# Graph neural network over 3125 nodes and 53125 edges

A Trainium2 kernel in raw Bass, and a series of changes to it. Each change is traced through the code, then its result is given.

A setup phase sorts the 53125 edges by destination block on the chip, into `NG` = 232 groups of 256 edge slots, each group tied to one of the `NB` = 25 blocks of 128 nodes. Each later phase is a block in which every engine that takes part runs its own program: `node_matmul` projects node features with two slots per buffer, and the edge phases run `pipeline`, which peels eight steps in front of a hardware loop of eight steps per trip and eight or more behind it. In an edge phase GpSimd gathers rows into a ring of eight buffers, the tensor engine forms transposes, masked logits and segment sums in PSUM, the vector engine keeps the running maxima and `acc`, and the scalar engine evacuates PSUM, takes exponentials and stages gather indices in `idx`. Counting semaphores order all of this: `w(eng, s, g, back)` waits until the event `s` has occurred for group g - back, so each program works at its own offset from g.

## The inputs

The reference program's inputs, by name, type and shape:

~~~text
x: float32 [3125, 128]
src: int32 [53125]
dst: int32 [53125]
edge_attr_128: float32 [53125, 128]
edge_weight1: float32 [53125, 1]
L0_gnn_W0: float32 [128, 256]
L0_gnn_as0: float32 [4, 64]
L0_gnn_ad0: float32 [4, 64]
L0_gnn_b0: float32 [256]
L0_gnn_W1: float32 [256, 256]
L0_gnn_as1: float32 [4, 64]
L0_gnn_ad1: float32 [4, 64]
L0_gnn_b1: float32 [256]
L0_gnn_W2: float32 [256, 128]
L0_gnn_as2: float32 [1, 128]
L0_gnn_ad2: float32 [1, 128]
L0_gnn_b2: float32 [128]
L1_gnn_W0: float32 [128, 128]
L1_gnn_att_src0: float32 [4, 32]
L1_gnn_att_dst0: float32 [4, 32]
L1_gnn_b0: float32 [128]
L1_gnn_W1: float32 [128, 128]
L1_gnn_att_src1: float32 [4, 32]
L1_gnn_att_dst1: float32 [4, 32]
L1_gnn_b1: float32 [128]
L2_gnn_gamma: float32 [128]
L2_gnn_beta: float32 [128]
L2_gnn_Wt: float32 [256, 128]
L2_gnn_bt: float32 [128]
L2_gnn_Wq: float32 [128, 128]
L2_gnn_bq: float32 [128]
L2_gnn_Wk: float32 [128, 128]
L2_gnn_bk: float32 [128]
L2_gnn_Wv: float32 [128, 128]
L2_gnn_bv: float32 [128]
L3_gnn_W1: float32 [128, 128]
L3_gnn_b1: float32 [128]
L3_gnn_W2: float32 [128, 128]
L3_gnn_b2: float32 [128]
~~~

## The kernel

This version passes the check below. Parts that the changes do not touch are left out, as marked.

~~~python
import concourse.bass as bass
from concourse import mybir
from contextlib import ExitStack
f32 = mybir.dt.float32
bf16 = mybir.dt.bfloat16
i32 = mybir.dt.int32
u32 = mybir.dt.uint32
ALU = mybir.AluOpType
ACT = mybir.ActivationFunctionType
AX = mybir.AxisListType
ds = bass.ds
N = 3125
E = 53125
P = 128
NB = -(-N // P)
LASTN = N - (NB - 1) * P
D = 128
TG = 2
GE = TG * P
NG = (E + NB * (GE - 1)) // GE
NT = NG * TG
EC = -(-E // P)
EFULL = E // EC
EREST = E - EFULL * EC
UN = 8
IG = 4
NEG = -1.0e30
SLOPE = 0.2
EPS_SM = 1e-16
EPS_LN = 1e-5
PEEL = UN
# ... lines 32 to 37 left out
def rows(ap1d):
    return ap1d.partition_broadcast(P)
def g_in(g, ahead):
    return not isinstance(g, int) or 0 <= g + ahead < NG
def pipeline(nc, blk, eng, step, last, lo=0, hi=0):
    def blocks(first, at, count):
        if not count:
            return None
        _, values = nc.values_load_multi_w_load_instructions(
            blk[0:1, ds(first, count)], engines=[eng.engine], min_val=0, max_val=NB - 1,
            skip_runtime_bounds_check_because="the setup clamps the blocks to 0 .. NB - 1")
        return {at + i: x for i, x in enumerate(values)}
    def steps(first, count, loaded, at):
        for r in range(count):
            step(first + r, (at + r) % UN, lambda a, r=r: loaded[r + a])
    front = blocks(0, 0, UN + hi)
    steps(0, PEEL, front, 0)
    with eng.Fori(0, (NG - 2 * PEEL) // UN) as j:
        mid = blocks(j * UN + (PEEL + lo), lo, UN + hi - lo)
        steps(j * UN + PEEL, UN, mid, 0)
    back = blocks(NG - PEEL + lo, lo, PEEL - lo)
    steps(NG - PEEL, last - (NG - PEEL), back, 0)
def gnn(nc, T, out, stop=None):
    ctx = ExitStack()
    sb = lambda n, s, d=f32: ctx.enter_context(nc.sbuf_tensor(n, s, d))
    sem = lambda n: ctx.enter_context(nc.semaphore(n))
    with ctx:
# ... lines 65 to 77 left out
        X = sb("X", [P, NB, D])
        Y = sb("Y", [P, NB, 256])
        Z = sb("Z", [P, NB, 266])
        acc = sb("acc", [P, NB, 260])
        QK = sb("QK", [P, NB, D + 1])
        V = sb("V", [P, NB, 8])
        small = sb("small", [P, 4, NB * 4])
        WA = sb("WA", [P, 2, 264])
        WR = sb("WR", [P, 2, 256])
# ... lines 87 to 90 left out
        H = [sb(f"H{i}", [P, TG, 266]) for i in range(UN)]
        EV = [sb(f"EV{i}", [P, TG, D]) for i in range(UN)]
        idx = [sb(f"idx{i}", [P, 2, IG * TG], u32) for i in range(2)]
        O = [sb(f"O{i}", [P, TG, P]) for i in range(UN)]
        NE = [sb(f"NE{i}", [P, TG, P], bf16) for i in range(UN)]
        OT = [sb(f"OT{i}", [P, TG, P]) for i in range(UN)]
# ... lines 97 to 108 left out
        pb = lambda n, s: ctx.enter_context(nc.psum_tensor(n, s, f32))
# ... lines 110 to 118 left out
        def link(eng, ins):
            steps[0] += 1
            ins.then_inc(s_step, 1)
            eng.wait_ge(s_step, steps[0])
        def load(eng, dst, src):
            loads[0] += 16
            eng.dma_start(dst, src).then_inc(s_load, 16)
        def loaded(eng):
            eng.wait_ge(s_load, loads[0])
        def setup():
            with ExitStack() as c2:
                sb2 = lambda n, s, d=f32: c2.enter_context(nc.sbuf_tensor(n, s, d))
                free = {"Y": [Y[:, :, :].rearrange("p b c -> p (b c)"), 0], "acc": [acc[:, :, :].rearrange("p b c -> p (b c)"), 0]}
                def carve(cols, dt=f32, where="Y"):
                    flat, at = free[where]
                    free[where][1] += cols
# ... lines 135 to 147 left out
                SC = 8
                rslot = [sb2(f"rslot{i}", [P, SC, 4]) for i in range(2)]
                dslot = [sb2(f"dslot{i}", [P, SC], u32) for i in range(2)]
                sorted_e = nc.dram_tensor("sorted_e", [P * NT, 4], f32).ap()
# ... lines 152 to 159 left out
                with nc.Block() as block:
                    @block.gpsimd
                    def _(g):
# ... lines 163 to 170 left out
                        for t, name in ((dst_i, "dst"), (src_i, "src"), (w_in, "edge_weight1")):
                            flat = T[name].rearrange("a b -> (a b)") if name == "edge_weight1" else T[name]
                            g.dma_start(t[0:EFULL, :], flat[0:EFULL * EC].rearrange("(p c) -> p c", c=EC)).then_inc(s_in, 16)
                            g.dma_start(t[EFULL:EFULL + 1, 0:EREST],
                                        flat[EFULL * EC:E].rearrange("(p c) -> p c", c=EREST)).then_inc(s_in, 16)
                        own(g.memset(ones[:, :], 1.0))
                        own(g.memset(ident[:, :], 0.0))
# ... lines 178 to 199 left out
                        g.wait_ge(s_padded, 16)
                        def scatter(j, h, cols):
                            g.wait_ge(s_slot, j + 1)
                            g.sem_inc(s_pool, 1)
# ... lines 204 to 208 left out
                        NS = EC // SC
# ... lines 210 to 217 left out
                    def _(v):
# ... lines 219 to 229 left out
                        with v.Fori(0, NB) as b:
                            v.tensor_scalar(eq[:, :], kb[:, :], bid[:, ds(b, 1)], None, ALU.is_equal).then_inc(s_eq, 1)
                            v.wait_ge(s_eq, b + 1)
                            v.tensor_tensor_scan(cnt[:, :], one_c[:, :], eq[:, :], 0.0, ALU.mult, ALU.add).then_inc(s_cnt, 1)
                            v.wait_ge(s_cnt, b + 1)
                            v.tensor_scalar(tot[:, ds(b, 1)], cnt[:, EC - 1:EC], 1.0, None, ALU.mult).then_inc(s_tot, 1)
                            v.tensor_tensor(eq[:, :], eq[:, :], cnt[:, :], ALU.mult).then_inc(s_mul, 1)
                            v.wait_ge(s_mul, b + 1)
# ... lines 238 to 266 left out
                        def slots(j, h):
                            v.tensor_copy(rslot[h][:, :, :], rec[:, ds(j * SC, SC), :]).then_inc(s_mul, 1)
                            v.tensor_copy(dslot[h][:, :], dest[:, ds(j * SC, SC)]).then_inc(s_slot, 1)
                        for h in range(2):
                            slots(h, h)
# ... lines 272 to 286 left out
                    def _(pe):
                        pe.wait_ge(s_tot, NB)
                        pe.matmul(psG[:, 0:NB], tri[:, :], tot[:, :], start=True, stop=True)
                        pe.matmul(psG[:, 64:64 + NB], ones[:, :], tot[:, :], start=True, stop=True).then_inc(s_pre, 1)
# ... lines 291 to 294 left out
        def node_matmul(src, K, W, cols, dst, bias=None):
            kt = K // P
            B = nm_base[0]
            nm_base[0] += NB
            def blocks(eng, step):
                step(0, 0)
                step(1, 1)
                pairs = (NB - 4) // 2 + 1
                with eng.Fori(1, pairs) as j:
                    step(j * 2, 0)
                    step(j * 2 + 1, 1)
                for b in range(2 * pairs, NB):
                    step(b, b % 2)
            def is_block(b, ahead):
                return not isinstance(b, int) or b + ahead < NB
            def w(eng, s, b, back):
                if not (isinstance(b, int) and b < back):
                    eng.wait_ge(s, b + (B + 1 - back))
            flat = lambda ap: ap.rearrange("p a c -> p (a c)")
            with nc.Block() as block:
                @block.vector
                def _(v):
                    def stage(b, s):
                        w(v, nm_tr, b, 2)
                        x = flat(src[:, ds(b, 1), :])
                        v.tensor_tensor(xs[s][:, 0:K], x, x, ALU.max).then_inc(nm_in, 1)
                    def step(b, s):
                        if is_block(b, 2):
                            stage(b + 2, s)
                        w(v, nm_mm, b, 0)
                        y = flat(dst[:, ds(b, 1), 0:cols])
                        if bias is not None:
                            ins = v.tensor_tensor(y, psS[s][:, 0:cols], bias, ALU.add)
                        else:
                            ins = v.tensor_scalar(y, psS[s][:, 0:cols], 0.0, None, ALU.add)
                        ins.then_inc(nm_out, 1)
                    stage(0, 0)
                    stage(1, 1)
                    blocks(v, step)
                @block.tensor
                def _(pe):
                    def tr(b, s):
                        w(pe, nm_in, b, 0)
                        w(pe, nm_ev, b, 2)
                        for k in range(kt):
                            ins = pe.transpose(psM[s][:, k, 0:P], xs[s][:, k * P:(k + 1) * P], ident[:, :])
                        ins.then_inc(nm_tr, 1)
                    def mm(b, s):
                        w(pe, nm_ev, b, 0)
                        w(pe, nm_out, b, 2)
                        for k in range(kt):
                            ins = pe.matmul(psS[s][:, 0:cols], xT[s][:, k, :], W[:, k, 0:cols],
                                            start=(k == 0), stop=(k == kt - 1))
                        ins.then_inc(nm_mm, 1)
                    def step(b, s):
                        if is_block(b, 1):
                            tr(b + 1, 1 - s)
                        mm(b, s)
                    tr(0, 0)
                    blocks(pe, step)
                @block.scalar
                def _(a):
                    def step(b, s):
                        w(a, nm_tr, b, 0)
                        w(a, nm_mm, b, 2)
                        a.activation(xT[s][:, 0:kt, :], psM[s][:, 0:kt, 0:P], ACT.Copy).then_inc(nm_ev, 1)
                    blocks(a, step)
        s_half = sem("s_half")
        halves = [0]
        def vector_act_vector(before, act_step, after):
            halves[0] += 2
            mark = halves[0]
            with nc.Block() as block:
                @block.vector
                def _(v):
                    before(v)
                    v.nop().then_inc(s_half, 1)
                    if after:
                        v.wait_ge(s_half, mark)
                        after(v)
                @block.scalar
                def _(a):
                    a.wait_ge(s_half, mark - 1)
                    act_step(a).then_inc(s_half, 1)
        ne_ready, p1_done, ev_done, p2_done, gm_done, t_done, t2_done, mn_done, d_done, m_done = (
            sem(n) for n in ("not_dst_ready", "transposed", "evacuated", "masked_ready", "tile_max_ready", "max_plus_dst",
                             "leaky_max_ready", "new_max_ready", "max_step_ready", "max_stored"))
        p3_done, z1_done, z2_done, z3_done, ex_done, hx_done, sg_done, sc_done, as_done, ac_done = (
            sem(n) for n in ("dst_terms_ready", "logit_sum", "logit_leaky", "logit_shifted", "exp_ready", "weighted_ready",
                             "segsum_ready", "rescale_ready", "acc_rescaled", "acc_added"))
# ... lines 385 to 388 left out
        def counts(n_src):
            mine = {}
            landed = TG * n_src * 16
            GB = base["gathered"]
# ... lines 393 to 398 left out
            def w(eng, s, g, back=0, per=1):
                B = start(s, per)
                if isinstance(g, int) and g < back:
                    return
                eng.wait_ge(s, g * per + (B + (1 - back) * per))
# ... lines 404 to 410 left out
            return w, rows_in, start, marks
        def stage_indices(a, sources, j, half):
            for q, (table, indices, dst, width) in enumerate(sources):
                a.activation(idx[half][:, q, :], indices[:, ds(j * (IG * TG), IG * TG)], ACT.Copy).then_inc(idx_ready, 1)
        def stage_when_due(a, sources, g, s, ahead):
            if (s + ahead + 5) % IG == 0 and g_in(g, ahead + 5):
                first = g + (ahead + 5)
                for q, (table, indices, dst, width) in enumerate(sources):
                    a.activation(idx[(s + ahead + 5) // IG % 2][:, q, :], indices[:, ds(first * TG, IG * TG)],
                                 ACT.Copy).then_inc(idx_ready, 1)
        def gathers(block, sources, consumed, start, marks, weigh=None):
            n_src = len(sources)
            B, IB = start(consumed, 1), marks
            @block.gpsimd
            def _(g):
                def body(j, first):
                    for half in range(2):
                        jj = j * 2 + half
                        g.wait_ge(idx_ready, jj * n_src + (IB + n_src))
                        g.sem_inc(go, 1)
                        for r in range(IG):
                            if weigh and not (first and half * IG + r < UN - 1):
                                weigh(g, jj * IG + (r + 1 - UN), (half * IG + r + 1) % UN)
                            if not first:
                                g.wait_ge(consumed, jj * IG + (B + r + 1 - UN))
                                g.sem_inc(go, 1)
                            for t in range(TG):
                                for q, (table, indices, dst, width) in enumerate(sources):
                                    g.indirect_dma_start(
                                        out=dst[half * IG + r][:, t, 0:width], out_offset=None, in_=table,
                                        in_offset=bass.IndirectOffsetOnAxis(
                                            ap=idx[half][:, q, r * TG + t:r * TG + t + 1], axis=0)).then_inc(gathered[half * IG + r], 16)
                body(0, True)
                with g.Fori(1, NG // UN) as j:
                    body(j, False)
                if weigh:
                    for r in range(NG + 1 - UN, NG):
                        weigh(g, r, r % UN)
        def gat_edges(table, C, Hn):
            W1c = C + 1
            RW = Hn * W1c
            RT = RW + (3 * Hn + 1) // 2
# ... lines 453 to 456 left out
            AS = [[h[:, t, RW:RT].bitcast(bf16)[:, 0:3 * Hn] for t in range(TG)] for h in H]
            acc4 = lambda b: acc[:, ds(b, 1), 0:RW].rearrange("p a (h c) -> p (a h) c", h=Hn)
            Vb = lambda b: V[:, ds(b, 1), :].rearrange("p a c -> p (a c)")
            G = [psG[:, 16 * i:16 * i + 16].rearrange("p (t c) -> p t c", t=TG) for i in range(2)]
# ... lines 461 to 466 left out
            with nc.Block() as block:
# ... lines 468 to 470 left out
                def _(v):
# ... lines 472 to 474 left out
                    def tile_max(g, s):
                        w(v, p2_done, g)
                        w(v, t_done, g, 1)
                        v.tensor_reduce(gm[:, 0:Hn], psM[s % 2][:, :, 0:Hn * P].rearrange("p t (h e) -> p h t e", h=Hn),
                                        AX.XY, ALU.max).then_inc(gm_done, 1)
                    def step(g, s, block_of):
                        hot, top, logit, add = (g_in(g, a) for a in (2, 0, -1, -5))
                        k, k5 = (s - 1) % UN, (s - 5) % UN
# ... lines 483 to 493 left out
                        if logit:
                            w(v, z1_done, g - 1)
                            v.scalar_tensor_tensor(z[k][:, :, 0:Hn], z[k][:, :, 0:Hn], SLOPE, z[k][:, :, 0:Hn],
                                                   ALU.mult, ALU.max).then_inc(z2_done, 1)
                        if top:
                            w(v, t_done, g)
                            v.scalar_tensor_tensor(tm[:, 0:Hn], tm[:, 0:Hn], SLOPE, tm[:, 0:Hn], ALU.mult, ALU.max).then_inc(t2_done, 1)
                        if logit:
                            w(v, z2_done, g - 1)
# ... lines 503 to 511 left out
                        if top:
                            w(v, t2_done, g)
                            v.tensor_tensor(mn[:, 0:Hn], tm[:, 0:Hn], Vb(b)[:, 4:4 + Hn], ALU.max).then_inc(mn_done, 1)
                        if add:
                            w(v, sg_done, g - 5)
# ... lines 517 to 522 left out
                        if top:
                            w(v, mn_done, g)
                            v.tensor_tensor(dm[s][:, 0:Hn], Vb(b)[:, 4:4 + Hn], mn[:, 0:Hn], ALU.subtract).then_inc(d_done, 1)
                            w(v, d_done, g)
                            v.tensor_tensor(Vb(b)[:, 4:4 + Hn], mn[:, 0:Hn], mn[:, 0:Hn], ALU.max).then_inc(m_done, 1)
                        if g_in(g, 1):
                            tile_max(g + 1, (s + 1) % UN)
# ... lines 530 to 534 left out
                def _(pe):
                    def transposes(g, s):
                        w(pe, ne_ready, g)
                        rows_in(pe, g, s)
                        w(pe, ev_done, g, 1)
                        for t in range(TG):
                            pe.transpose(psTb[:, t * P:(t + 1) * P], NE[s][:, t, :], identb[:, :])
                        for t in range(TG):
                            ins = pe.matmul(psT[0:3 * Hn, (TG + t) * P:(TG + t + 1) * P], AS[s][t], identb[:, :],
                                            start=True, stop=True)
                        ins.then_inc(p1_done, 1)
                    def masked(g, s):
                        i = s % 2
                        w(pe, ev_done, g)
                        for t in range(TG):
                            pe.matmul(psM[i][:, t, 0:Hn * P].rearrange("p (h e) -> p h e", h=Hn), NE[s][:, t, :],
                                      bc(neg_ident[:, :], 1, Hn), start=True, stop=False)
                            for h in range(Hn):
                                ins = pe.matmul(psM[i][:, t, h * P:(h + 1) * P], sel[:, h, :], asT[s % 4][0:3 * Hn, t, :],
                                                start=False, stop=(h == Hn - 1))
                        ins.then_inc(p2_done, 1)
                    def dst_terms(g, s, b):
                        i = s % 2
                        w(pe, m_done, g)
                        for t in range(TG):
                            ins = pe.matmul(G[i][:, t, :], OT[s][:, t, :], Vb(b), start=True, stop=True)
                        ins.then_inc(p3_done, 1)
                    def segment_sum(g, s):
                        w(pe, hx_done, g)
                        w(pe, ac_done, g, 2)
                        for t in range(TG):
                            ins = pe.matmul(psS[s % 2][:, 0:RW], O[s][:, t, :], Hx[s % 4][:, t, 0:RW], start=(t == 0),
                                            stop=(t == TG - 1))
                        ins.then_inc(sg_done, 1)
                    def step(g, s, block_of):
                        if g_in(g, -1):
                            dst_terms(g - 1, (s - 1) % UN, block_of(-1))
                        if g_in(g, -5):
                            segment_sum(g - 5, (s - 5) % UN)
                        if g_in(g, 1):
                            masked(g + 1, (s + 1) % UN)
                        if g_in(g, 2):
                            transposes(g + 2, (s + 2) % UN)
                    transposes(0, 0)
                    transposes(1, 1)
                    masked(0, 0)
                    pipeline(nc, blk, pe, step, NG + 5, lo=-4)
                @block.scalar
                def _(a):
                    def evacuate(g, s):
                        w(a, ne_ready, g)
                        a.activation(O[s][:, :, :], NE[s][:, :, :], ACT.Identity, scale=-1.0, bias=ones[:, 0:1])
                        w(a, p1_done, g)
                        a.activation(OT[s][:, :, :], psTb[:, 0:TG * P].rearrange("p (t e) -> p t e", t=TG),
                                     ACT.Identity, scale=-1.0, bias=ones[:, 0:1])
                        a.activation(asT[s % 4][0:3 * Hn, :, :],
                                     psT[0:3 * Hn, TG * P:2 * TG * P].rearrange("p (t e) -> p t e", t=TG),
                                     ACT.Copy).then_inc(ev_done, 1)
                    def exps(g, s):
                        w(a, z3_done, g)
                        w(a, sg_done, g, 4)
                        a.activation(Hx4[s % 4][:, :, :, C], z[s][:, :, 0:Hn], ACT.Exp).then_inc(ex_done, 1)
                    def rescale(g, s):
                        w(a, d_done, g)
                        a.activation(sc[s][:, 0:Hn], dm[s][:, 0:Hn], ACT.Exp).then_inc(sc_done, 1)
                    def step(g, s, block_of):
                        if g_in(g, 2):
                            evacuate(g + 2, (s + 2) % UN)
                            stage_when_due(a, sources, g, s, 2)
                        if g_in(g, -1):
                            exps(g - 1, (s - 1) % UN)
                        if g_in(g, 0):
                            rescale(g, s)
                    stage_indices(a, sources, 0, 0)
                    stage_indices(a, sources, 1, 1)
                    evacuate(0, 0)
                    evacuate(1, 1)
                    pipeline(nc, blk, a, step, NG + 1)
        pj_done, gl_done, at1, at2, at_done = (sem(n) for n in (
            "projected", "gelu_ready", "dot_ready", "dot_bias_ready", "attn_ready"))
        def edge_attention(table, ev):
            w, rows_in, start, marks = counts(2)
            pE = [psM[0][:, i, 0:TG * D].rearrange("p (t c) -> p t c", t=TG) for i in range(2)]
            pQ = [psM[1][:, i, 0:TG * (D + 1)].rearrange("p (t c) -> p t c", t=TG) for i in range(2)]
            pA = [m[:, TG * D:2 * TG * D].rearrange("p (t c) -> p t c", t=TG) for m in psS]
            G = [psG[:, 16 * i:16 * i + TG] for i in range(2)]
            V0 = lambda b: V[:, ds(b, 1), 0:1].rearrange("p a c -> p (a c)")
            accb = lambda b: acc[:, ds(b, 1), 0:D + 1].rearrange("p a c -> p (a c)")
            with nc.Block() as block:
                sources = [(table[:, :], e_src, H, D), (ev, e_id, EV, D)]
                gathers(block, sources, pj_done, start, marks)
                @block.vector
                def _(v):
                    def not_dst(g, s):
                        v.tensor_tensor(NE[s][:, :, :], bc(iota_row[:, :], 1, TG), bc(e_ld[:, ds(g * TG, TG)], 2, P),
                                        ALU.not_equal).then_inc(ne_ready, 1)
                    def step(g, s, block_of):
                        s1, s2, s3, s5 = (s - 1) % UN, (s - 2) % UN, (s - 3) % UN, (s - 5) % UN
                        hot, dot, top, shift, wgt, add = (g_in(g, a) for a in (3, 0, -1, -2, -3, -5))
                        if dot:
                            w(v, gl_done, g)
                            for t in range(TG):
                                v.tensor_tensor_reduce(junk[:, t, :], Tt[s][:, t, :], pQ[s % 2][:, t, 0:D], 1.0, 0.0, ALU.mult,
                                                       ALU.add, accum_out=attn[s][:, t:t + 1]).then_inc(at1, 1)
                        if top:
                            b = block_of(-1)
                            w(v, p2_done, g - 1)
                            v.tensor_reduce(gm[:, 0:1], pA[s1 % 2], AX.XY, ALU.max).then_inc(gm_done, 1)
                        if dot:
                            w(v, at1, g, 0, TG)
                            v.tensor_tensor(attn[s][:, :], attn[s][:, :], pQ[s % 2][:, :, D], ALU.add).then_inc(at2, 1)
                        if shift:
                            w(v, p3_done, g - 2)
                            v.tensor_tensor(z[s2][:, :, 0], attn[s2][:, :], G[s2 % 2], ALU.subtract).then_inc(z3_done, 1)
                        if dot:
                            w(v, at2, g)
                            v.tensor_tensor(attn[s][:, :], attn[s][:, :], e_w[:, ds(g * TG, TG)], ALU.mult).then_inc(at_done, 1)
                        if top:
                            w(v, gm_done, g - 1)
                            v.tensor_tensor(mn[:, 0:1], gm[:, 0:1], V0(b), ALU.max).then_inc(mn_done, 1)
                        if top:
                            w(v, mn_done, g - 1)
                            v.tensor_tensor(dm[s1][:, 0:1], V0(b), mn[:, 0:1], ALU.subtract).then_inc(d_done, 1)
                        if add:
                            b5 = block_of(-5)
                            w(v, sc_done, g - 5)
                            w(v, sg_done, g - 5)
                            w(v, ac_done, g - 5, 1)
                            v.scalar_tensor_tensor(accb(b5), accb(b5), sc[s5][:, 0:1], psS[s5 % 2][:, 0:D + 1], ALU.mult,
                                                   ALU.add).then_inc(ac_done, 1)
                        if hot:
                            not_dst(g + 3, (s + 3) % UN)
                        if top:
                            w(v, d_done, g - 1)
                            v.tensor_tensor(V0(b), mn[:, 0:1], mn[:, 0:1], ALU.max).then_inc(m_done, 1)
                        if wgt:
                            w(v, ex_done, g - 3)
                            x = Hx[s3 % 4]
                            v.tensor_tensor(x[:, :, 0:D], Tt[s3][:, :, :], x[:, :, D:D + 1].to_broadcast([P, TG, D]),
                                            ALU.mult).then_inc(hx_done, 1)
                    for g in range(3):
                        not_dst(g, g)
                    pipeline(nc, blk, v, step, NG + 5, lo=-8)
                @block.tensor
                def _(pe):
                    def transposes(g, s):
                        w(pe, ne_ready, g)
                        rows_in(pe, g, s)
                        w(pe, ev_done, g, 1)
                        for t in range(TG):
                            pe.transpose(psTb[:, t * P:(t + 1) * P], NE[s][:, t, :], identb[:, :])
                        for t in range(TG):
                            ins = pe.transpose(psT[:, (TG + t) * P:(TG + t + 1) * P], EV[s][:, t, :], ident[:, :])
                        ins.then_inc(p1_done, 1)
# ... lines 689 to 699 left out
                    def masked(g, s):
                        i = s % 2
                        w(pe, at_done, g)
                        for t in range(TG):
                            pe.matmul(pA[i][:, t, :], NE[s][:, t, :], neg_ident[:, :], start=True, stop=False)
                            ins = pe.matmul(pA[i][:, t, :], attn[s][:, t:t + 1].to_broadcast([P, P]), ident[:, :],
                                            start=False, stop=True)
                        ins.then_inc(p2_done, 1)
                    def dst_max(g, s, b):
# ... lines 709 to 711 left out
                        ins.then_inc(p3_done, 1)
                    def segment_sum(g, s):
                        w(pe, hx_done, g)
                        for t in range(TG):
                            ins = pe.matmul(psS[s % 2][:, 0:D + 1], O[s][:, t, :], Hx[s % 4][:, t, 0:D + 1], start=(t == 0),
                                            stop=(t == TG - 1))
                        ins.then_inc(sg_done, 1)
                    def step(g, s, block_of):
                        if g_in(g, 2):
                            project(g + 2, (s + 2) % UN, block_of(2))
                        if g_in(g, 3):
                            transposes(g + 3, (s + 3) % UN)
                        if g_in(g, -4):
                            segment_sum(g - 4, (s - 4) % UN)
                        if g_in(g, 0):
                            masked(g, s)
                        if g_in(g, -1):
                            dst_max(g - 1, (s - 1) % UN, block_of(-1))
# ... lines 730 to 736 left out
                def _(a):
                    def evacuate(g, s):
                        w(a, ne_ready, g)
                        a.activation(O[s][:, :, :], NE[s][:, :, :], ACT.Identity, scale=-1.0, bias=ones[:, 0:1])
                        w(a, p1_done, g)
                        a.activation(OT[s][:, :, :], psTb[:, 0:TG * P].rearrange("p (t e) -> p t e", t=TG),
                                     ACT.Identity, scale=-1.0, bias=ones[:, 0:1])
                        a.activation(evT[s % 4][:, :, :], psT[:, TG * P:2 * TG * P].rearrange("p (t e) -> p t e", t=TG),
                                     ACT.Copy).then_inc(ev_done, 1)
                    def gelu(g, s):
                        w(a, pj_done, g)
                        a.activation(Tt[s][:, :, :], pE[s % 2], ACT.Gelu).then_inc(gl_done, 1)
                    def exps(g, s):
                        w(a, z3_done, g)
                        a.activation(Hx[s % 4][:, :, D], z[s][:, :, 0], ACT.Exp).then_inc(ex_done, 1)
                    def rescale(g, s):
                        w(a, d_done, g)
                        a.activation(sc[s][:, 0:1], dm[s][:, 0:1], ACT.Exp).then_inc(sc_done, 1)
                    def step(g, s, block_of):
                        if s % 2:
                            for back in (3, 2):
                                if g_in(g, -back):
                                    exps(g - back, (s - back) % UN)
                                    rescale(g - back, (s - back) % UN)
                            for ahead in (1, 2):
                                if g_in(g, ahead):
                                    gelu(g + ahead, (s + ahead) % UN)
                        if g_in(g, 3):
                            evacuate(g + 3, (s + 3) % UN)
                            stage_when_due(a, sources, g, s, 3)
                    stage_indices(a, sources, 0, 0)
                    stage_indices(a, sources, 1, 1)
                    for g in range(3):
                        evacuate(g, g)
                    for g in range(2):
                        gelu(g, g)
                    pipeline(nc, blk, a, step, NG + 2)
        def edge_sums(table):
            w, rows_in, start, marks = counts(1)
            accb = lambda b: acc[:, ds(b, 1), 0:D].rearrange("p a c -> p (a c)")
            with nc.Block() as block:
# ... lines 778 to 780 left out
                def _(v):
                    def onehot(g, s):
                        for t in range(TG):
                            ins = v.tensor_scalar(O[s][:, t, :], iota_row[:, :], e_ld[:, ds(g * TG + t, 1)], None, ALU.is_equal)
                        ins.then_inc(ne_ready, 1)
                    def accumulate(g, s, b):
                        w(v, ac_done, g, 1)
                        w(v, sg_done, g)
                        v.tensor_tensor(accb(b), accb(b), psS[s % 2][:, 0:D], ALU.add).then_inc(ac_done, 1)
                    def step(g, s, block_of):
                        if g_in(g, 2):
                            onehot(g + 2, (s + 2) % UN)
                        if g_in(g, -1):
                            accumulate(g - 1, (s - 1) % UN, block_of(-1))
                    onehot(0, 0)
                    onehot(1, 1)
                    pipeline(nc, blk, v, step, NG + 1, lo=-4)
                @block.tensor
                def _(pe):
                    def step(g, s, block_of):
                        w(pe, ne_ready, g)
                        rows_in(pe, g, s)
                        w(pe, ac_done, g, 2)
                        for t in range(TG):
                            ins = pe.matmul(psS[s % 2][:, 0:D], O[s][:, t, :], H[s][:, t, 0:D], start=(t == 0), stop=(t == TG - 1))
                        ins.then_inc(sg_done, 1)
                    pipeline(nc, blk, pe, step, NG)
                @block.scalar
                def _(a):
                    def step(g, s, block_of):
                        if g_in(g, 5) and (s + 5) % IG == 0:
                            w(a, sg_done, g)
                            a.sem_inc(go, 1)
                            stage_when_due(a, sources, g, s, 0)
                    stage_indices(a, sources, 0, 0)
                    stage_indices(a, sources, 1, 1)
                    pipeline(nc, blk, a, step, NG)
        def loads_of(pairs):
            with nc.Block() as block:
                @block.sync
                def _(sp):
                    for dst, src in pairs:
                        load(sp, dst, src)
                    loaded(sp)
        def vector_part(program):
            with nc.Block() as block:
                @block.vector
                def _(v):
                    program(v)
        def store_table(table, cols):
            with nc.Block() as block:
                @block.sync
                def _(sp):
                    load(sp, table.rearrange("(b p) c -> p b c", p=P), Z[:, :, 0:cols])
                    loaded(sp)
        def head_rows(ap, C, Hn):
            return ap[:, :, 0:Hn * (C + 1)].rearrange("p b (h c) -> p b h c", h=Hn)
        def denominators(v, den, Hn):
# ... lines 839 to 841 left out
            return r
        def row(i, cols):
            return bc(brow[:, i, 0:cols], 1, NB)
        def layernorm_into(src, dst, tmp, gamma=None, beta=None):
            mean, var = small[:, 1, 0:NB], small[:, 2, 0:NB]
            def before(v):
# ... lines 848 to 860 left out
        def gat_layer(name, src, K, W, a_s, a_d, b, C, Hn, own_edge=False):
            kt = K // P
            HC, RW = Hn * C, Hn * (C + 1)
            RT = RW + (3 * Hn + 1) // 2
            table = nc.dram_tensor(f"table_{name}", [NB * P, RT], f32).ap()
# ... lines 866 to 903 left out
            gat_edges(table, C, Hn)
        def heads_out(v, dst, C, Hn):
            a4 = head_rows(acc, C, Hn)
            r = denominators(v, a4[:, :, :, C], Hn)
            link(v, v.tensor_tensor(dst.rearrange("p b (h c) -> p b h c", h=Hn), a4[:, :, :, 0:C], bc(r, 3, C), ALU.mult))
            link(v, v.tensor_tensor(dst, dst, row(0, Hn * C), ALU.add))
        def elu_out():
            def before(v):
                heads_out(v, Y[:, :, :], 64, 4)
                link(v, v.tensor_scalar(Z[:, :, 0:256], Y[:, :, :], 0.0, None, ALU.min))
# ... lines 914 to 916 left out
            vector_act_vector(before, lambda a: a.activation(Z[:, :, 0:256], Z[:, :, 0:256], ACT.Exp), after)
        def add_norm(src):
            vector_part(lambda v: link(v, v.tensor_tensor(X[:, :, :], X[:, :, :], src, ALU.add)))
            layernorm_into(X[:, :, :], X[:, :, :], Z[:, :, 0:D])
        def transposed_weight(dst):
            halves[0] += 1
            mark = halves[0]
            with nc.Block() as block:
                @block.tensor
                def _(pe):
                    pe.transpose(psS[0][:, 0:P], WR[:, 0, 0:D], ident[:, :]).then_inc(s_half, 1)
                @block.vector
                def _(v):
                    v.wait_ge(s_half, mark)
                    link(v, v.tensor_copy(dst, psS[0][:, 0:P]))
        Yl, Yr = Y[:, :, 0:D], Y[:, :, D:2 * D]
        def finish(src):
            with nc.Block() as block:
                @block.sync
                def _(sp):
                    load(sp, out[0:(NB - 1) * P, :].rearrange("(b p) c -> p b c", p=P), src[:, 0:NB - 1, :])
                    load(sp, out[(NB - 1) * P:N, :], src[0:LASTN, NB - 1, :])
                    loaded(sp)
# ... lines 940 to 953 left out
        vector_part(lambda v: heads_out(v, Yl, 128, 1))
        add_norm(Yl)
        if stop == "l0":
            return finish(X)
        gat_layer("l1a", X[:, :, :], D, T["L1_gnn_W0"], T["L1_gnn_att_src0"], T["L1_gnn_att_dst0"], T["L1_gnn_b0"], 32, 4)
        def relu_out(v):
            heads_out(v, Yl, 32, 4)
            link(v, v.tensor_scalar(Yl, Yl, 0.0, None, ALU.max))
        vector_part(relu_out)
        gat_layer("l1b", Yl, D, T["L1_gnn_W1"], T["L1_gnn_att_src1"], T["L1_gnn_att_dst1"], T["L1_gnn_b1"], 32, 4)
        vector_part(lambda v: heads_out(v, Yl, 32, 4))
        add_norm(Yl)
        if stop == "l1":
            return finish(X)
        Wt = T["L2_gnn_Wt"]
        loads_of([(brow[:, 0, 0:D], rows(T["L2_gnn_gamma"])), (brow[:, 1, 0:D], rows(T["L2_gnn_beta"])),
                  (brow[:, 2, 0:D], rows(T["L2_gnn_bt"])), (brow[:, 3, 0:D], rows(T["L2_gnn_bq"])),
                  (WA[:, 0, 0:D], Wt[0:D, :]), (WT2[:, :], Wt[D:2 * D, :])])
        vector_part(lambda v: link(v, v.tensor_copy(Yr, X[:, :, :])))
        layernorm_into(Yr, Yl, Z[:, :, 0:D], row(0, D), row(1, D))
        table2 = nc.dram_tensor("table_l2", [NB * P, D], f32).ap()
        node_matmul(Yl, D, WA, D, Z, brow[:, 2, 0:D])
        store_table(table2, D)
        loads_of([(WA[:, 0, 0:D], T["L2_gnn_Wq"]), (WR[:, 0, 0:D], T["L2_gnn_Wk"]),
                  (vec[:, 0, 0:1], T["L2_gnn_bk"].rearrange("(a b) -> a b", b=1))])
        node_matmul(Yl, D, WA, D, Yr, brow[:, 3, 0:D])
        transposed_weight(WA[:, 0, 0:D])
        vector_part(lambda v: link(v, v.tensor_copy(WA[:, 0, D:D + 1], vec[:, 0, 0:1])))
        node_matmul(Yr, D, WA, D + 1, QK)
        def clear2(v):
            link(v, v.memset(V[:, :, :], NEG))
            link(v, v.memset(acc[:, :, 0:D + 1], 0.0))
        vector_part(clear2)
        edge_attention(table2, T["edge_attr_128"])
        loads_of([(WA[:, 0, 0:D], T["L2_gnn_Wv"]), (brow[:, 0, 0:D], rows(T["L2_gnn_bv"]))])
        def averages(v):
            r = denominators(v, acc[:, :, D:D + 1], 1)
            link(v, v.tensor_tensor(Yl, acc[:, :, 0:D], r.to_broadcast([P, NB, D]), ALU.mult))
            link(v, v.tensor_tensor(small[:, 1, 0:NB].rearrange("p (b a) -> p b a", a=1), acc[:, :, D:D + 1], r, ALU.mult))
        vector_part(averages)
        node_matmul(Yl, D, WA, D, Z)
        def value_bias(v):
            link(v, v.tensor_tensor(Yl, bc(small[:, 1, 0:NB], 2, D), row(0, D), ALU.mult))
            link(v, v.tensor_tensor(Z[:, :, 0:D], Z[:, :, 0:D], Yl, ALU.add))
        vector_act_vector(value_bias, lambda a: a.activation(Yl, Z[:, :, 0:D], ACT.Gelu), None)
        vector_part(lambda v: link(v, v.tensor_tensor(Yl, Yl, X[:, :, :], ALU.add)))
        add_norm(Yl)
        if stop == "l2":
# ... lines 1002 to 1006 left out
        table3 = nc.dram_tensor("table_l3", [NB * P, D], f32).ap()
        def relu(v, dst):
            link(v, v.tensor_scalar(dst, dst, 0.0, None, ALU.max))
        def messages(v):
            relu(v, Z[:, :, 0:D])
            link(v, v.memset(acc[:, :, 0:D], 0.0))
# ... lines 1013 to 1015 left out
        loads_of([(WR[:, 0, 0:D], T["L3_gnn_W2"])])
        transposed_weight(WA[:, 0, 0:D])
        vector_part(lambda v: link(v, v.tensor_tensor(Yl, acc[:, :, 0:D], X[:, :, :], ALU.add)))
        node_matmul(Yl, D, WA, D, Yr, brow[:, 1, 0:D])
        vector_part(lambda v: relu(v, Yr))
        add_norm(Yr)
        finish(X)
def kernel(**inputs):
    import numpy as _np
    import concourse.bacc as _bacc
    from concourse import mybir as _mybir
    from concourse.bass_utils import run_bass_kernel_spmd as _run
    nc = _bacc.Bacc("TRN2", target_bir_lowering=False, num_devices=1)
    arrays, T = {}, {}
    for name, a in inputs.items():
        a = _np.ascontiguousarray(a)
        arrays[f"in_{name}"] = a
        T[name] = nc.dram_tensor(f"in_{name}", a.shape, _mybir.dt.from_np(a.dtype), kind="ExternalInput").ap()
    out = nc.dram_tensor("out_0", (N, D), f32, kind="ExternalOutput").ap()
    gnn(nc, T, out)
    r = _run(nc, [arrays], core_ids=[0])
    return r.results[0]["out_0"]
~~~

## The check

Each version is built for the chip and then run in the instruction-level simulator with its race detector on. The run must end, and the outputs must be finite and agree with the reference within bounds. A version can fail by a data race (a PSUM bank conflict among them), a semaphore race, a deadlock, NaN or inf, wrong values, a read of memory that it has not written, or a refusal by the build. The simulator fills memory that was never written with NaN and refuses most reads of bytes that still belong to an earlier tile.

## Change 1, to the kernel above

~~~diff
--- before.py
+++ after.py
@@ -567,18 +567,18 @@
                                             stop=(t == TG - 1))
                         ins.then_inc(sg_done, 1)
                     def step(g, s, block_of):
-                        if g_in(g, -1):
-                            dst_terms(g - 1, (s - 1) % UN, block_of(-1))
-                        if g_in(g, -5):
-                            segment_sum(g - 5, (s - 5) % UN)
                         if g_in(g, 1):
                             masked(g + 1, (s + 1) % UN)
                         if g_in(g, 2):
                             transposes(g + 2, (s + 2) % UN)
+                        if g_in(g, -3):
+                            segment_sum(g - 3, (s - 3) % UN)
+                        if g_in(g, 0):
+                            dst_terms(g, s, block_of(0))
                     transposes(0, 0)
                     transposes(1, 1)
                     masked(0, 0)
-                    pipeline(nc, blk, pe, step, NG + 5, lo=-4)
+                    pipeline(nc, blk, pe, step, NG + 3)
                 @block.scalar
                 def _(a):
                     def evacuate(g, s):
@@ -592,7 +592,6 @@
                                      ACT.Copy).then_inc(ev_done, 1)
                     def exps(g, s):
                         w(a, z3_done, g)
-                        w(a, sg_done, g, 4)
                         a.activation(Hx4[s % 4][:, :, :, C], z[s][:, :, 0:Hn], ACT.Exp).then_inc(ex_done, 1)
                     def rescale(g, s):
                         w(a, d_done, g)
@@ -600,7 +599,6 @@
                     def step(g, s, block_of):
                         if g_in(g, 2):
                             evacuate(g + 2, (s + 2) % UN)
-                            stage_when_due(a, sources, g, s, 2)
                         if g_in(g, -1):
                             exps(g - 1, (s - 1) % UN)
                         if g_in(g, 0):
~~~

In `gat_edges` the change reorders the tensor engine's step, runs `dst_terms` and `segment_sum` at other offsets, and removes the `sg_done` wait in `exps` and the call to `stage_when_due`. Two things are to be checked: whether `segment_sum` has finished with a slot of `Hx4` before `exps` rewrites it, and whether `idx_ready` reaches every count that `gathers` waits for.

`segment_sum` reads `Hx[s % 4]`, so `exps` of group k rewrites the slot that `segment_sum` of k - 4 read. In scalar step g, `exps` of g - 1 follows `evacuate(g + 2, (s + 2) % UN)`, which waits on `p1_done`. The tensor engine issues those transposes behind `segment_sum` of g - 4, and by the Trainium skill's TensorE page matmuls complete in program order. The last three steps have no `evacuate`; there the logits need `dst_terms` of their own group, issued behind `segment_sum` three groups back. The slot is free.

`stage_indices(a, sources, 0, 0)` and `stage_indices(a, sources, 1, 1)` add 2 * `n_src` to `idx_ready`, covering groups 0 to 7. No other line of this scalar program adds to it. `body(0, True)` passes and calls `weigh` for group 0 only. The next trip has jj = 2 and waits for `IB` + 3 * `n_src`, ahead of `weigh` for group 1.

So tensor step 4 stops in `segment_sum` of group 1 on `hx_done`, in front of `dst_terms` of group 4. The vector engine lacks those terms, `evacuate` of group 7 lacks `ne_ready`, and nothing can raise `idx_ready`.

Verdict: it deadlocks.

Result: the version deadlocked.

~~~text
DeadlockException: Deadlock detected!
simulate(): machine quiescent with 27 timeline(s) still parked — deadlock:
  core 0 I-1072: parked on SemWait { wait: SyncWait { sync_type: semaphore, id: 118, ant_name: Some("dst_terms_ready"), wait_mode: sem_ge_imm, wait_value: Some(5), wait_reg: None }, receive_overhead_ns: 7 }
  core 0 I-1073: parked on DeviceAcquire { device: Engine { engine: DVE, component: WAIT_STAGE }, role: OTHER, parts: DeviceParts { mask: 65535, mode: 0 } }
  core 0 I-20829: parked on DeviceAcquire { device: Engine { engine: DVE, component: WAIT_STAGE }, role: OTHER, parts: DeviceParts { mask: 65535, mode: 0 } }
  core 0 I-20904: parked on DeviceAcquire { device: Engine { engine: PE, component: WAIT_STAGE }, role: OTHER, parts: DeviceParts { mask: 65535, mode: 0 } }
[cut]
~~~

## Change 2, to the kernel above

~~~diff
--- before.py
+++ after.py
@@ -567,18 +567,18 @@
                                             stop=(t == TG - 1))
                         ins.then_inc(sg_done, 1)
                     def step(g, s, block_of):
-                        if g_in(g, -1):
-                            dst_terms(g - 1, (s - 1) % UN, block_of(-1))
-                        if g_in(g, -5):
-                            segment_sum(g - 5, (s - 5) % UN)
                         if g_in(g, 1):
                             masked(g + 1, (s + 1) % UN)
                         if g_in(g, 2):
                             transposes(g + 2, (s + 2) % UN)
+                        if g_in(g, -3):
+                            segment_sum(g - 3, (s - 3) % UN)
+                        if g_in(g, 0):
+                            dst_terms(g, s, block_of(0))
                     transposes(0, 0)
                     transposes(1, 1)
                     masked(0, 0)
-                    pipeline(nc, blk, pe, step, NG + 5, lo=-4)
+                    pipeline(nc, blk, pe, step, NG + 3)
                 @block.scalar
                 def _(a):
                     def evacuate(g, s):
@@ -592,7 +592,6 @@
                                      ACT.Copy).then_inc(ev_done, 1)
                     def exps(g, s):
                         w(a, z3_done, g)
-                        w(a, sg_done, g, 4)
                         a.activation(Hx4[s % 4][:, :, :, C], z[s][:, :, 0:Hn], ACT.Exp).then_inc(ex_done, 1)
                     def rescale(g, s):
                         w(a, d_done, g)
~~~

In `gat_edges` the change reorders the tensor engine's step, runs `dst_terms` for group g and `segment_sum` for group g - 3, and removes the `sg_done` wait from `exps`. Two things are to be checked: whether the remaining waits order `segment_sum`'s read of an `Hx4` slot before `exps` rewrites it, and whether `segment_sum`'s wait on `hx_done` ahead of `dst_terms` closes no cycle.

`exps` of group k rewrites the `Hx4` slot that `segment_sum` of k - 4 read. In scalar step g, `exps` of g - 1 stands behind `evacuate(g + 2, (s + 2) % UN)` and its `w(a, p1_done, g)`. Those transposes belong to tensor step g; `segment_sum` of g - 4 went out in step g - 1, and the Trainium skill's TensorE page has matmuls complete in program order, so the read of g - 5 is over. In the last three steps, without `evacuate`, the logits need `dst_terms` of their own group, issued behind `segment_sum` three groups back.

In tensor step g, `segment_sum` of g - 3 waits on `hx_done`. That needs `exps` of g - 3: `dst_terms` of g - 3 from tensor step g - 3 and `transposes` of g from step g - 2. GpSimd calls `weigh` for g - 3 ahead of gathering g + 4, whose indices were staged by scalar step g - 3. `w(pe, ac_done, g, 2)` asks for the add of g - 5, which stands before `m_done` in vector step g and needs `sg_done` from tensor step g - 2. Nothing comes from `dst_terms` of g, so no circle closes.

Verdict: it passes the check.

Result: the version passed the check.

## Change 3, to the kernel above

~~~diff
--- before.py
+++ after.py
@@ -314,22 +314,10 @@
             with nc.Block() as block:
                 @block.vector
                 def _(v):
-                    def stage(b, s):
+                    def step(b, s):
                         w(v, nm_tr, b, 2)
-                        x = flat(src[:, ds(b, 1), :])
-                        v.tensor_tensor(xs[s][:, 0:K], x, x, ALU.max).then_inc(nm_in, 1)
-                    def step(b, s):
-                        if is_block(b, 2):
-                            stage(b + 2, s)
-                        w(v, nm_mm, b, 0)
-                        y = flat(dst[:, ds(b, 1), 0:cols])
-                        if bias is not None:
-                            ins = v.tensor_tensor(y, psS[s][:, 0:cols], bias, ALU.add)
-                        else:
-                            ins = v.tensor_scalar(y, psS[s][:, 0:cols], 0.0, None, ALU.add)
-                        ins.then_inc(nm_out, 1)
-                    stage(0, 0)
-                    stage(1, 1)
+                        v.tensor_tensor(xs[s][:, 0:K], src[:, ds(b, 1), :].rearrange("p a k -> p (a k)"),
+                                        src[:, ds(b, 1), :].rearrange("p a k -> p (a k)"), ALU.max).then_inc(nm_in, 1)
                     blocks(v, step)
                 @block.tensor
                 def _(pe):
@@ -347,10 +335,8 @@
                                             start=(k == 0), stop=(k == kt - 1))
                         ins.then_inc(nm_mm, 1)
                     def step(b, s):
-                        if is_block(b, 1):
-                            tr(b + 1, 1 - s)
+                        tr(b, s)
                         mm(b, s)
-                    tr(0, 0)
                     blocks(pe, step)
                 @block.scalar
                 def _(a):
@@ -358,6 +344,10 @@
                         w(a, nm_tr, b, 0)
                         w(a, nm_mm, b, 2)
                         a.activation(xT[s][:, 0:kt, :], psM[s][:, 0:kt, 0:P], ACT.Copy).then_inc(nm_ev, 1)
+                        w(a, nm_mm, b, 0)
+                        a.sem_inc(go, 1)
+                        a.activation(dst[:, ds(b, 1), 0:cols].rearrange("p a c -> p (a c)"), psS[s][:, 0:cols],
+                                     ACT.Copy).then_inc(nm_out, 1)
                     blocks(a, step)
         s_half = sem("s_half")
         halves = [0]
~~~

In `node_matmul` the change removes the look-ahead from the vector and tensor programs and moves the copy of `psS` into `dst` to the scalar engine. Two things are to be checked: whether `nm_tr`, `nm_ev`, `nm_mm` and `nm_out` keep every slot of `xs`, `psM`, `xT` and `psS` until it is read, and whether `dst` includes `bias` for callers that pass one.

`xs`, `psM`, `xT` and `psS` have two slots, s = b % 2. The vector engine waits on `nm_tr` of b - 2 before it refills `xs[s]`, and `tr(b, s)` waits on `nm_ev` of b - 2 before it writes `psM[s]`. The scalar engine waits on `nm_mm` of b - 2 before it refills `xT[s]`. `mm(b, s)` waits on `nm_out` of b - 2, and the moved copy adds one to `nm_out` per block behind `w(a, nm_mm, b, 0)`. Every slot is kept until read, in all 25 blocks.

The branch `ins = v.tensor_tensor(y, psS[s][:, 0:cols], bias, ALU.add)` was the only instruction that read `bias`. The new line copies `psS[s][:, 0:cols]` with `ACT.Copy` and takes no bias operand, so `dst` holds the bare product.

Three printed calls pass a bias. `brow[:, 2, 0:D]`, loaded from `L2_gnn_bt`, is missing from the stored `table2`. `brow[:, 3, 0:D]`, from `L2_gnn_bq`, is missing from the queries behind `QK`. `brow[:, 1, 0:D]` is missing from the last `Yr`, which goes through `relu` and `add_norm(Yr)` into the `X` that `finish(X)` stores. The output is that of a network without these biases.

Verdict: it gives wrong values.

Result: the version gave wrong values.

~~~text
output 0 (3125, 128): relative error 1.816e-01 (under 2e-2 is asked for); farthest at (2454, 63): 0.0969877615571022 for 1.4265919923782349
~~~
